# A change to a kernel

A Trainium2 kernel in raw Bass. Each change is traced through the code before it is run; then its result is given, and at the end why.

## The inputs

From the reference program:

~~~python
kernel_name = 'mk_xattn_ffn_d1_seqx_r4_f78b94'
~~~

The reference program's inputs, by name, type and shape:

~~~text
x: float32 [4, 512, 256]
ctx_1024: float32 [4, 1024, 256]
mask_BxS2_ik0: int32 [4, 1024]
L0_xattn_w_q: float32 [256, 256]
L0_xattn_w_k: float32 [256, 256]
L0_xattn_w_v: float32 [256, 256]
L0_xattn_w_o: float32 [256, 256]
L0_ffn_ln1_weight: float32 [256]
L0_ffn_ln1_bias: float32 [256]
L0_ffn_ln2_weight: float32 [256]
L0_ffn_ln2_bias: float32 [256]
L0_ffn_qkv_weight: float32 [384, 256]
L0_ffn_proj_weight: float32 [256, 256]
L0_ffn_router_weight: float32 [8, 256]
L0_ffn_moe_w1: float32 [8, 256, 512]
L0_ffn_moe_w2: float32 [8, 512, 256]
~~~

## The kernel

This version passes the check below. Parts that the changes do not touch are left out, as marked.

~~~python
import numpy as np
import concourse.bass as bass
from concourse import mybir
from contextlib import ExitStack
F32 = mybir.dt.float32
F32R = mybir.dt.float32r
BF16 = mybir.dt.bfloat16
I32 = mybir.dt.int32
U32 = mybir.dt.uint32
ALU = mybir.AluOpType
ACT = mybir.ActivationFunctionType
AX = mybir.AxisListType
P = 128
B, SQ, SK, D = 4, 512, 1024, 256
H, DK = 16, 16
KC = D // P
QT, KT = SQ // P, SK // P
NT = B * QT
# ... lines 19 to 31 left out
def attention_order():
    def maxes(quad):
        return [("max", quad, hp, qt, kh) for hp in range(2) for qt in range(QT) for kh in range(2)] + [("nm", quad), ("mxt", quad)]
    before = [("rate", 0), ("xn", 0), ("w", "q"), ("c", 0, 1), ("w", "k"), ("xT", 0), ("k", 0, 1, 0), ("k", 0, 1, 1), ("rope", 0, 1), ("c", 0, 0),
              ("q", 0, 0), ("q", 0, 1), ("rope", 0, 2), ("k", 0, 0, 0), ("k", 0, 0, 1), ("rope", 0, 0), ("w", "v"), ("w", "o"), ("rate", 1)]
# ... lines 37 to 57 left out
    def place(time):
        g = next(g for g in range(GROUPS) if begins[g + 1] > time)
        return g + (time - begins[g]) / lengths[g]
    for quad in range(1, QUADS):
        first, last = when(max(8 * (quad - 1) - LEAD, 0)), when(8 * quad - LEAD)
        todo = maxes(quad)
        timed += [(place(first + (last - first) * n / (len(todo) - 1)), j) for n, j in enumerate(todo[:-1])] + [(place(last) + 0.6, todo[-1])]
# ... lines 65 to 68 left out
        first, later = rest[:1], rest[1:]
# ... lines 70 to 77 left out
    after = [("out", QUADS - 1), ("oT", B - 1), ("oP", B - 1, 0), ("oP", B - 1, 1)]
    order = before + [j for now in steps for what, j in now if what in ("job", "finish")] + after
# ... lines 80 to 87 left out
def cross_attention(nc, ctx, io, xt, wide, narrow, values):
    order, index, before, group_steps, after = attention_order()
    def sb(name, shape, dt=F32):
        return ctx.enter_context(nc.sbuf_tensor(name, shape, dt))
    def sem(name):
        return ctx.enter_context(nc.semaphore(name))
    ident = sb("ident", [P, P])
    w_hi = {w: sb(f"w{w}_hi", [P, KC, D], F32R) for w in "qkvo"}
    w_lo = {w: sb(f"w{w}_lo", [P, KC, D], F32R) for w in "qkvo"}
# ... lines 97 to 105 left out
    xT_hi = sb("xT_hi", [P, KC, SQ], F32R)
    xT_lo = sb("xT_lo", [P, KC, SQ], F32R)
# ... lines 108 to 112 left out
    qst = [sb(f"qst{i}", [P, PAIRS, SQ], F32R) for i in range(3)]
    kst = [sb(f"kst{i}", [P, PAIRS, SK], F32R) for i in range(3)]
    mx = [sb(f"mx{i}", [P, QT, 2, 2, 2]) for i in range(2)]
    nm = sb("nm", [P, QT, 2, 2])
    mh = [sb(f"mh{i}", [P, QT, 2, 2, 2], F32R) for i in range(2)]
    mxp = sb("mxp", [8, SQ])
    vaug = [sb(f"vaug{i}", [P, KT, H, DK + 1]) for i in range(2)]
    NP = 8
    probs = sb("probs", [P, NP, SQ])
# ... lines 122 to 124 left out
    outT = sb("outT", [P, SQ])
    ones = outT[0:2, :]
    rec = sb("rec", [P, 16])
    attn = sb("attn", [P, QT, D])
    xn = attn
    aT_hi, aT_lo = xT_hi, xT_lo
    q_dram = nc.dram_tensor("q_pieces", [B, 3, 2, P, SQ], F32, kind="Internal").ap()
    k_dram = nc.dram_tensor("k_pieces", [B, R_MAX, H, SK], F32, kind="Internal").ap()
    x_in = [sem(f"x_in{b}") for b in range(B)]
    w_in = {w: sem(f"w{w}_in") for w in "qkvo"}
    ident_in, mask_in = sem("ident_in"), sem("mask_in")
    tab_in = [sem(f"tab_in{i}") for i in range(2)]
    c_in, first_in, quad_in = sem("c_in"), sem("first_in"), sem("quad_in")
    ones_set, ones_in, mask_set = sem("ones_set"), sem("ones_in"), sem("mask_set")
    shut_out = [sem(f"shut_out{b}") for b in range(B)]
    keep_in = [sem(f"keep_in{i}") for i in range(2)]
    stack_in = [sem(f"stack_in{i}") for i in range(3)]
    maxrow_in = [sem(f"maxrow_in{i}") for i in range(2)]
    turned_out = [sem(f"turned_out{i}") for i in range(3)]
    values_prepared = sem("values_prepared")
    var_set, std_set = sem("var_set"), sem("std_set")
    dve_step, pool_step = sem("dve_step"), sem("pool_step")
    pe_done, dve_done, act_done, pool_done = sem("pe_done"), sem("dve_done"), sem("act_done"), sem("pool_done")
    score_ready, exp_done, pv_done, outT_set = sem("score_ready"), sem("exp_done"), sem("pv_done"), sem("outT_set")
# ... lines 149 to 171 left out
    ring = [j for j in before if in_ring(j)]
# ... lines 173 to 183 left out
    def by_pool(j):
        return pool_done, pool_no[j]
    def by_splitter(j):
        return by_pool(j) if lo_by_pool(j) else by_dve(j)
    def by_turner(j):
        return by_dve(j) if j in BY_DVE else by_pool(j)
    def slot_of(j):
        return narrow[ring_no[j] % 3][:, :] if in_ring(j) else wide[wide_no[j] % 2]
# ... lines 192 to 203 left out
    def set_of(b, part):
        return 2 if (b, part) == (0, 2) else in_sets.index(("rope", b, part)) % 2
# ... lines 206 to 215 left out
    block = ctx.enter_context(nc.Block())
    @block.sync
    def _(sp):
        def load_x(b):
            sp.dma_start(xt[:, QT * b:QT * b + QT, :],
                         io["x"][SQ * b:SQ * b + SQ, :].rearrange("(t p) d -> p t d", p=P)).then_inc(x_in[b], 16)
        def load_context(b, g):
# ... lines 223 to 225 left out
            sp.dma_start(craw[:, :, :], io["ctxT"][:, SK * b + 512 * g:SK * b + 512 * g + 512].rearrange("(k p) t -> p k t", p=P)).then_inc(c_in, 16)
        def load_keep(b, g):
# ... lines 228 to 230 left out
            sp.dma_start(keep[n % 2][:, :].bitcast(I32), io["mask"].rearrange("(b k) p -> b (k p)", b=B)[b:b + 1, 512 * g:512 * g + 512].to_broadcast([P, 512])).then_inc(keep_in[n % 2], 16)
        def store_turned(b, part):
            sp.wait_ge(*by_turner(("rope", b, part)))
            i = set_of(b, part)
            for n, src in enumerate((turn_a, turn_a, turn_b) if part == 2 else (turn_a, turn_b, turn_a)):
                if part == 2:
                    dst = q_dram[b, n].rearrange("e p t -> p e t")
                else:
                    dst = k_dram[b, DK * n:DK * n + DK, :, 512 * part:512 * part + 512].rearrange("(e d) h t -> (d h) e t", e=2)
                sp.dma_start(dst, src[i][:, :, :]).then_inc(turned_out[i], 16)
        def stored(b, part):
            sp.wait_ge(*sets_stored(("rope", b, part)))
# ... lines 243 to 247 left out
        def load_queries(u, heads=slice(0, PAIRS)):
            b, c = divmod(u, 2)
            freed(u)
            stored(b, 2)
# ... lines 252 to 254 left out
        def load_keys(u, heads=slice(0, PAIRS)):
            b, c = divmod(u, 2)
            freed(u)
            stored(b, 0)
            stored(b, 1)
# ... lines 260 to 264 left out
        def load_table(half):
            sp.dma_start(tab[:, half, :, :], io["tab"][:, half]).then_inc(tab_in[half], 16)
# ... lines 267 to 276 left out
        sp.dma_start(turn_b[1][:, :, :], io["ctxT"][:, 0:512].rearrange("(k p) t -> p k t", p=P)).then_inc(first_in, 16)
# ... lines 278 to 280 left out
        sp.dma_start(mask_i[:, :], io["mask"]).then_inc(mask_in, 16)
# ... lines 282 to 328 left out
    def turn(engine, step, settle, b, part):
        i = set_of(b, part)
        a, z = turn_a[i], turn_b[i]
        taken = ("rope", b, part) in BY_DVE
        cos, sin = (tab[:, part % 2, n, :].unsqueeze(1).to_broadcast([P, 2, 512]) for n in range(2))
        if part < 2 and not taken:
            n = k_blocks.index(("rope", b, part))
# ... lines 336 to 339 left out
        if part < 2 or not taken:
# ... lines 341 to 345 left out
        step(engine.tensor_tensor(z[:, 1, :], z[:, 1, :], a[:, 0, :], ALU.add))
# ... lines 347 to 353 left out
    def _(pool):
        steps = [0]
        def step(ins):
            steps[0] += 1
            ins.then_inc(pool_step, 1)
        def settle():
            pool.wait_ge(pool_step, steps[0])
        nc.gpsimd.memset(ones, 1.0).then_inc(ones_set, 1)
        pool.wait_ge(ones_set, 1)
        for i in range(3):
            for r in (0, HALF):
                pool.dma_start(qst[i][r + R_MASK:r + R_MAX, :, :].bitcast(F32),
                               ones[0:1, :].unsqueeze(1).to_broadcast([1, PAIRS, 512])).then_inc(ones_in, 16)
                pool.dma_start(kst[i][r + R_MAX:r + R_ALL, :, :].rearrange("r h (a n) -> r (h a) n", n=512).bitcast(F32),
                               ones.unsqueeze(1).to_broadcast([2, 2 * PAIRS, 512])).then_inc(ones_in, 16)
        for i in range(2):
            nc.gpsimd.memset(vaug[i][:, :, :, DK:DK + 1], 1.0).then_inc(values_prepared, 1)
        for j in order:
# ... lines 372 to 383 left out
            else:
                b, part = j[1:]
                pool.wait_ge(*by_act(("q", b, 1) if part == 2 else ("k", b, part, 1)))
                pool.wait_ge(tab_in[part % 2], 16)
                if part < 2:
                    pool.wait_ge(*kept(j))
                turn(nc.gpsimd, step, settle, b, part).then_inc(pool_done, 1)
    @block.scalar
    def _(act):
        def load_weight(w):
            act.dma_start(wraw[w], io["w" + w].rearrange("(k p) n -> p k n", p=P)).then_inc(w_in[w], 16)
        load_weight("q")
        load_weight("k")
        act.dma_start(ident[:, :], io["ident"]).then_inc(ident_in, 16)
        for w in "vo":
            load_weight(w)
        def job(j):
            kind = j[0]
            if kind == "rate":
                tiles = slice(0, QT) if j[1] == 0 else slice(QT, NT)
# ... lines 404 to 418 left out
            elif kind in ("q", "k"):
                b, part, eo = (j[1], 2, j[2]) if kind == "q" else j[1:]
                block_of = ("rope", b, part)
                if set_before(block_of):
                    act.wait_ge(*sets_stored(set_before(block_of)))
                dst, src = turn_a[set_of(b, part)][:, eo, :], slot
# ... lines 425 to 438 left out
        def exponential(n):
# ... lines 440 to 442 left out
            nc.scalar.activation(probs[:, n % NP, :], narrow[ring_no["score", n] % 3][:, :], ACT.Exp, scale=DK ** -0.5).then_inc(exp_done, 1)
        def take_out(quad):
# ... lines 445 to 447 left out
            nc.scalar.activation(outT[:, :], values[:, :], ACT.Copy).then_inc(outT_set, 1)
# ... lines 449 to 452 left out
        for w in ("v", "o"):
            act.wait_ge(*by_pool(("w", w)))
# ... lines 455 to 466 left out
    def _(dve):
        steps = [0]
        def step(ins):
            steps[0] += 1
            ins.then_inc(dve_step, 1)
        def settle():
            dve.wait_ge(dve_step, steps[0])
        def statistics(i, batches):
            for b in batches:
                dve.wait_ge(x_in[b], 16)
                for t in range(QT * b, QT * b + QT):
                    step(nc.vector.bn_stats(stats[:, t, :], xt[:, t, :]))
            settle()
            tiles = slice(QT * batches[0], QT * batches[-1] + QT)
# ... lines 481 to 490 left out
        nc.vector.memset(values[:, :], 0.0).then_inc(values_prepared, 1)
        for j in order:
# ... lines 493 to 503 left out
            if kind == "xn":
# ... lines 505 to 509 left out
                for t in range(QT):
                    last = nc.vector.tensor_scalar(xn[:, t, :], xt[:, QT * b + t, :], mv[:, QT * b + t, 0:1],
                                                   rstd[:, QT * b + t:QT * b + t + 1], ALU.subtract, ALU.mult)
# ... lines 513 to 528 left out
            elif kind == "rope":
                b, part = j[1:]
                dve.wait_ge(*by_dve(("q", b, 1) if part == 2 else ("k", b, part, 1)))
                dve.wait_ge(tab_in[part % 2], 16)
                last = turn(nc.vector, step, settle, b, part)
# ... lines 534 to 547 left out
            elif kind == "max":
                quad, hp, qt, kh = j[1:]
                last = nc.vector.tensor_reduce(mx[quad % 2][:, qt, :, hp, kh], slot[:, :, :], axis=AX.X, op=ALU.max)
            elif kind == "nm":
                quad = j[1]
                dve.wait_ge(*by_dve(("max", quad, 1, QT - 1, 1)))
                step(nc.vector.tensor_reduce(nm[:, :, :, :], mx[quad % 2][:, :, :, :, :], axis=AX.X, op=ALU.max, negate=True))
# ... lines 555 to 560 left out
            elif kind == "out":
# ... lines 562 to 568 left out
                o = slot[:, 0, :].rearrange("p (q h e) -> p q h e", q=QT, e=32)
                step(nc.vector.reciprocal(rec[:, :].rearrange("p (q h e) -> p q h e", q=QT, e=1), o[:, :, :, DK:DK + 1]))
                settle()
                last = nc.vector.tensor_tensor(attn[:, :, first:first + 64].rearrange("p q (h d) -> p q h d", d=DK), o[:, :, :, 0:DK],
                                               rec[:, :].rearrange("p (q h e) -> p q h e", q=QT, e=1).to_broadcast([P, QT, 4, DK]),
                                               ALU.mult)
            elif kind == "oP":
                b, n = j[1:]
                xb = xt[:, QT * b + 2 * n:QT * b + 2 * n + 2, :]
                last = nc.vector.tensor_tensor(xb, slot[:, 0, :].rearrange("p (t d) -> p t d", d=D), xb, ALU.add)
            last.then_inc(dve_done, 1)
    @block.tensor
    def _(pe):
        pe.wait_ge(ident_in, 16)
        def product(out, left, right, part=None):
            passes = [(a, c, k) for a, c in ((0, 0), (0, 1), (1, 0)) for k in range(KC)]
            for n, (a, c, k) in enumerate(passes):
                if part is None or n // KC in part:
                    last = nc.tensor.matmul(out, left(a, k), right(c, k), start=n == 0, stop=n == len(passes) - 1)
            return last
        def weight(w, cols=slice(0, D)):
# ... lines 590 to 607 left out
        def project(j, halves):
            kind, slot = j[0], slot_of(j)
            if kind == "q":
                passes = [(0, 1), (2,)]
                for i in halves:
                    last = product(slot, weight("q", slice(P * j[2], P * j[2] + P)), transposed(slice(0, SQ)), passes[i])
# ... lines 614 to 618 left out
            elif kind == "v":
                b, g, n = j[1:]
                for i in halves:
                    last = product(slot[:, D * i:D * i + D], context(g, slice(P * (2 * n + i), P * (2 * n + i) + P)), weight("v"))
            else:
                b, n = j[1:]
                for i in halves:
                    t = 2 * n + i
                    last = product(slot[:, 0, D * i:D * i + D], transposed(slice(P * t, P * t + P)), weight("o"))
# ... lines 628 to 635 left out
        def job(j):
# ... lines 637 to 642 left out
            if kind == "xT":
                pe.wait_ge(*by_dve(("xn", j[1])))
                for k in range(KC):
                    for t in range(QT):
# ... lines 647 to 661 left out
            elif kind == "mxt":
                pe.wait_ge(*by_dve(("nm", j[1])))
                for qt in range(QT):
                    last = nc.tensor.transpose(slot[0:8, P * qt:P * qt + P],
                                               mh[j[1] % 2][:, qt, :, :, :].rearrange("p i l h -> p (i l h)").bitcast(F32), ident[:, :])
            elif kind == "out":
                pe.wait_ge(outT_set, j[1] + 1)
                for qt in range(QT):
                    last = nc.tensor.transpose(slot[:, 0, P * qt:P * qt + P], outT[:, P * qt:P * qt + P], ident[:, :])
            elif kind == "oT":
                pe.wait_ge(*by_dve(("out", 4 * j[1] + 3)))
                for k in range(KC):
                    for t in range(QT):
                        last = nc.tensor.transpose(slot[:, k, P * t:P * t + P], attn[:, t, P * k:P * k + P], ident[:, :])
            last.then_inc(pe_done, 1)
        def score(n):
# ... lines 678 to 684 left out
            nc.tensor.matmul(narrow[ring_no["score", n] % 3][:, :], kst[u % 3][r:r + R_ALL, h, P * kt:P * kt + P],
                             qst[u % 3][r:r + R_ALL, h, :], start=True, stop=True).then_inc(score_ready, 1)
        def weigh(g):
# ... lines 688 to 695 left out
            for hq in range(4):
                h = 4 * (g // 8 % 4) + hq
                last = nc.tensor.matmul(values[32 * hq:32 * hq + DK + 1, :], vaug[b % 2][:, kt, h, :], probs[:, (4 * g + hq) % NP, :],
# ... lines 699 to 717 left out
E_, F, EH = 8, 512, 4
FC = F // P
REP = H // EH
QKV = D + 2 * EH * DK
LEAST = -3.4028234663852886e38
TOKENS = B * SQ
TILES = 2 * TOKENS // P + E_ - 1
ROWS = (E_ - 1) * TOKENS + TILES * P
def latency(item):
    return {"stats": 2, "root": 1, "first": 1.3, "keep": 1.3, "moments": 3., "again": 1., "rates": 1., "norm": 3.6, "turn": 1, "qkv": 0.5, "score": 0.9 * (item[-1] + 1), "exps": 5, "shares": 3,
            "mix": 0.96 * (item[-1] + 1), "out": 0.8, "router": 2.8, "gates": 3, "rank": 0.3, "place": 2.5, "scatter": 4}[item[0]]
def second_block_order():
# ... lines 730 to 744 left out
        return [x for s in range(B) for x in (("qkv", j, s), ("score", j, s))]
    def attend(j):
        return [("exps", j), ("shares", j), ("mix", j, 0), ("keep", j)] + [("mix", j, s) for s in range(1, B)]
    def project(j):
        return turns(j, 1) + [("out", j, s) for s in range(B)]
    def end(j):
        return [("stats", j), ("root", j, 2), ("norm", j)] + turns(j, 2) + [("router", j), ("gates", j), ("rank", j), ("place", j), ("scatter", j)]
    order = moments(0) + [("first", 0)] + turns(0, 0) + merge(scores(0), moments(1)) + attend(0)
    for j in range(1, QT):
        order += merge(project(j - 1), [("first", j)]) + merge(turns(j, 0) + scores(j), end(j - 1)) + attend(j)
    order += project(QT - 1) + end(QT - 1)
    order.insert(order.index(("first", 0)) + 1, ("weights", 0))
    order.insert(order.index(("first", 0)) + 2, ("weights", 1))
    behind = [("score", 0, 1), ("score", 0, 3), ("mix", 0, 1), ("mix", 0, 3), ("out", 0, 1), ("out", 0, 3), ("score", 1, 1), ("score", 1, 3),
              ("mix", 1, 1), ("mix", 1, 3), ("out", 1, 1), ("out", 1, 3), ("score", 2, 1), ("score", 2, 3), ("mix", 2, 1), ("mix", 2, 3)]
# ... lines 760 to 766 stand in the diff
    def sb(name, shape, dt=F32):
        return ctx.enter_context(nc.sbuf_tensor(name, shape, dt))
    def sem(name):
        return ctx.enter_context(nc.semaphore(name))
    ident = sb("ident2", [P, P])
    raw = [sb("raw1", [P, KC, F]), sb("raw2", [P, FC, D])]
    router = sb("router", [P, KC, E_])
    qkvw_hi, qkvw_lo = sb("qkvw_hi", [P, KC, QKV], F32R), sb("qkvw_lo", [P, KC, QKV], F32R)
    projw_hi, projw_lo = sb("projw_hi", [P, KC, D], F32R), sb("projw_lo", [P, KC, D], F32R)
    lncol = sb("lncol", [P, 2, KC])
    lnrow = sb("lnrow", [P, 2, D])
    below = sb("below", [P, P])
# ... lines 779 to 785 stand in the diff
    var1, std1 = sb("var1", [P, QT, B]), sb("std1", [P, QT, B])
    rate1, rate2 = sb("rate1", [P, QT, B]), sb("rate2", [P, QT, B])
    mv = sb("mv2", [P, B, 2])
    varc, std, rstd = sb("varc2", [P, B]), sb("std2", [P, B]), sb("rstd2", [P, B])
    hs = [sb(f"h{i}", [P, B, D]) for i in range(2)]
    norm = sb("norm", [P, B, D])
    y2 = norm
    full = sb("full", [P, KC, 512])
    yT_hi, yT_lo = sb("yT_hi", [P, KC, 512], F32R), sb("yT_lo", [P, KC, 512], F32R)
    qkv = sb("qkv", [P, B, QKV])
    prod = [sb(f"prod{i}", [P, B, D]) for i in range(2)]
    sc = sb("sc", [P, B, B, H])
    share = sc
    top, den = (prod[i][:, 0, 0:B * H].rearrange("p (s h) -> p s h", h=H) for i in range(2))
    ao = full[:, :, :].rearrange("p k (h d) -> p (k h) d", d=D)
    stats1 = hs[1][:, 0, 0:QT * B * 6].rearrange("p (t s n) -> p t s n", t=QT, n=6)
    logits = sb("logits", [P, B, E_])
    stats = logits[:, :, 0:6]
    lmax, gsum = sb("lmax", [P, B]), sb("gsum", [P, B])
    best = sb("best", [P, B, 8])
    which = sb("which", [P, B, 8], U32)
    chosen = sb("chosen", [P, 2, B, E_])
    both = sb("both", [P, B, E_])
    counts = [sb(f"counts{i}", [P, B + 1, E_]) for i in range(2)]
# ... lines 810 to 816 stand in the diff
    found = prod[1][0:1, 0, 0:2 * TILES].rearrange("p (r n) -> p r n", r=2)
    path_banks = [narrow[2], values]
    rank_bank = narrow[0]
    xv = xt[:, :, :].rearrange("p (s t) d -> p s t d", s=B)
    weights = ((raw[0][:, :, 0:QKV], qkvw_hi, qkvw_lo), (raw[1][:, 0:KC, :], projw_hi, projw_lo))
# ... lines 822 to 828 stand in the diff
    ON_ACT = ("weights", "expert", "root", "turn", "qkv", "exps", "router")
    ON_DVE = ("weights", "moments", "again", "rates", "stats", "first", "keep", "norm", "turn", "score", "exps", "shares", "mix", "out", "router", "gates", "place")
    ON_POOL = ("expert", "score", "mix", "out")
    def alone(item):
        return item[0] in ("score", "mix") and item[2] == B - 1
    def on_dve(item):
        return item[0] in ON_DVE and not (item[0] == "turn" and item[2] == 2)
    def counted(mine):
        n, out = 0, {}
        for item in order:
            if mine(item):
                n += 1
                out[item] = n
        return out
# ... lines 843 to 850 left out
    def by_pool(item):
        return pool_done, pool_no[item]
# ... lines 853 to 859 left out
        return by_act(before_it[-1]) if before_it[-1][0] == "qkv" or (before_it[-1][0] == "turn" and before_it[-1][2] != 1) else by_dve(before_it[-1])
    def full_read(item):
        n = index[item]
        before_it = [i for i in order[:n] if i[0] == "turn" and i[2] != 1 and i[3] == item[3]]
        if not before_it:
            return None
        return by_dve(before_it[-1]) if before_it[-1][2] == 0 else by_pe(("router", before_it[-1][1]))
    products = [i for i in order if i[0] in ("score", "mix")]
    block = ctx.enter_context(nc.Block())
    @block.sync
    def _(sp):
        sp.dma_start(ident[:, :], io["ident"]).then_inc(const_in, 16)
        sp.dma_start(lncol[:, :, :], io["lncol"]).then_inc(const_in, 16)
        sp.dma_start(weights[0][0], io["wqkv"].rearrange("(k p) n -> p k n", p=P)).then_inc(raw_in[0], 16)
# ... lines 874 to 893 stand in the diff
                store(item[1])
                continue
            e, i = item[1:]
# ... lines 897 to 903 stand in the diff
        return qkv[:, s, a:a + EH * DK].rearrange("p (g r d) -> p g r d", g=EH, r=1).to_broadcast([P, EH, REP, DK])
    def by_group(a):
        return a.rearrange("p (g r d) -> p g r d", g=EH, r=REP)
    def group(g):
        return slice(0, 1) if g == 0 else slice(1, QT)
    def multiply(engine, item, buf):
        kind, j, s = item
        for t in range(s + 1):
            if kind == "score":
                last = engine.tensor_tensor(by_group(buf[:, t, :]), by_group(qkv[:, s, 0:D]), shared(j, t, D), ALU.mult)
            else:
                weight = share[:, s, t, :].rearrange("p (g r d) -> p g r d", g=EH, d=1).to_broadcast([P, EH, REP, DK])
                last = engine.tensor_tensor(by_group(buf[:, t, :]), weight, shared(j, t, D + EH * DK), ALU.mult)
        return last
    @block.gpsimd
    def _(pool):
# ... lines 920 to 928 left out
        for item in order:
# ... lines 930 to 940 left out
            elif kind == "out":
                j, s = item[1:]
                pool.wait_ge(*by_dve(item))
                nc.gpsimd.tensor_tensor(xv[:, s, j, :], xv[:, s, j, :], hs[j % 2][:, s, :], ALU.add).then_inc(pool_done, 1)
            elif kind == "scatter":
                j = item[1]
                pool.wait_ge(*by_dve(("place", j)))
                if j == 0:
                    pool.wait_ge(pad_out, 16)
                for i in range(2):
                    for s in range(B):
                        pool.indirect_dma_start(meta_dram, bass.IndirectOffsetOnAxis(rows_to[j % 2][:, i, s:s + 1], 0),
                                                meta[j % 2][:, i, s, :], None).then_inc(scattered[j % 2], 16)
    @block.scalar
    def _(act):
        for item in order:
# ... lines 957 to 973 left out
            elif kind == "turn":
                j, r, k = item[1:]
                act.wait_ge(*by_pe(item))
                if (j, r, k) == (0, 0, 0):
                    act.wait_ge(const_in, 16 * 10)
# ... lines 979 to 1005 left out
    def _(dve):
        steps = [0]
        def step(ins):
            steps[0] += 1
            ins.then_inc(dve_step, 1)
# ... lines 1011 to 1020 left out
        def normalise(tile):
# ... lines 1022 to 1025 left out
            for s in range(B):
                last = nc.vector.scalar_tensor_tensor(out=y2[:, s, :], in0=norm[:, s, :], scalar=rstd[:, s:s + 1], in1=lnrow[:, 1, :], op0=ALU.mult, op1=ALU.add)
# ... lines 1028 to 1036 left out
        for item in order:
# ... lines 1038 to 1050 left out
            elif kind == "moments":
                g = group(item[1])
                tiles = [(t, s) for t in range(g.start, g.stop) for s in range(B)]
                for t, s in tiles:
                    step(nc.vector.bn_stats(stats1[:, t, s, :], xv[:, s, t, :]))
# ... lines 1056 to 1076 left out
            elif kind == "first":
# ... lines 1078 to 1080 left out
                if j > 1:
                    dve.wait_ge(*by_pe(("turn", j - 2, 2, 1)))
                    dve.wait_ge(y_out, 16 * (j - 1))
                for s in range(B):
                    last = nc.vector.tensor_scalar(norm[:, s, :], xv[:, s, j, :], mv1[:, j, s, 0:1], rate2[:, j, s:s + 1], ALU.subtract, ALU.mult)
            elif kind == "keep":
                j = item[1]
                if j > 1:
                    dve.wait_ge(*by_pool(("out", j - 2, B - 1)))
                for s in range(B):
                    last = nc.vector.tensor_scalar(hs[j % 2][:, s, :], xv[:, s, j, :], mv1[:, j, s, 0:1], rate1[:, j, s:s + 1], ALU.subtract, ALU.mult)
            elif kind == "norm":
                j = item[1]
                dve.wait_ge(*by_act(("root", j, 2)))
                dve.wait_ge(*by_pe(("turn", min(j + 1, QT - 1), 0, 1)))
                if j > 0:
                    dve.wait_ge(*by_pe(("turn", j - 1, 2, 1)))
                    dve.wait_ge(y_out, 16 * j)
                else:
                    dve.wait_ge(const_in, 16 * 10)
# ... lines 1101 to 1108 left out
            elif kind == "score":
# ... lines 1110 to 1115 left out
                else:
                    dve.wait_ge(*by_pool(item))
                last = nc.vector.tensor_reduce(sc[:, s, 0:s + 1, :], buf[:, 0:s + 1, :].rearrange("p t (h d) -> p t h d", h=H),
                                               axis=AX.X, op=ALU.add)
            elif kind == "exps":
                j = item[1]
                if j > 0:
                    dve.wait_ge(*by_pool(("mix", j - 1, B - 2)))
                step(nc.vector.tensor_reduce(top[:, :, :], sc[:, :, :, :].rearrange("p s t h -> p s h t"), axis=AX.X, op=ALU.max))
                settle()
                last = nc.vector.tensor_tensor(share[:, :, :, :], sc[:, :, :, :], top[:, :, :].unsqueeze(2).to_broadcast([P, B, B, H]), ALU.subtract)
            elif kind == "shares":
                dve.wait_ge(*by_act(("exps", item[1])))
                step(nc.vector.tensor_reduce(den[:, :, :], share[:, :, :, :].rearrange("p s t h -> p s h t"), axis=AX.X, op=ALU.add))
# ... lines 1130 to 1133 left out
            elif kind == "mix":
# ... lines 1135 to 1139 left out
                else:
                    dve.wait_ge(*by_pool(item))
# ... lines 1142 to 1145 left out
                else:
                    last = nc.vector.tensor_reduce(ao[:, s, :], buf[:, 0:s + 1, :].rearrange("p t c -> p c t"), axis=AX.X, op=ALU.add)
            elif kind == "out":
# ... lines 1149 to 1151 left out
                last = nc.vector.tensor_tensor(h, path_banks[bank(item)][:, 0:D], h, ALU.add)
            elif kind == "router":
                dve.wait_ge(*by_pe(item))
                lv = path_banks[0][:, 0:B * E_].rearrange("p (s e) -> p s e", e=E_)
                step(nc.vector.tensor_reduce(lmax[:, :], lv, axis=AX.X, op=ALU.max))
                settle()
                last = nc.vector.tensor_tensor(logits[:, :, :], lv, per_tile(lmax[:, :]), ALU.subtract)
            elif kind == "gates":
# ... lines 1160 to 1163 left out
                step(nc.vector.tensor_reduce(gsum[:, :], logits[:, :, :], axis=AX.X, op=ALU.add))
# ... lines 1165 to 1178 left out
                last = nc.vector.tensor_tensor(both[:, :, :], chosen[:, 0, :, :], chosen[:, 1, :, :], ALU.add)
            elif kind == "place":
# ... lines 1181 to 1183 left out
                if j > 1:
                    dve.wait_ge(scattered[j % 2], 16 * 8 * (j // 2))
                ranks, totals = (rank_bank[:, B * E_ * i:B * E_ * (i + 1)].rearrange("p (s e) -> p s e", e=E_) for i in range(2))
                for s in range(B):
                    step(nc.vector.tensor_tensor(now[:, s + 1, :], now[:, s, :], totals[:, s, :], ALU.add))
                    settle()
                step(nc.vector.tensor_copy(after[:, 0, :], now[:, B, :]))
                step(nc.vector.tensor_tensor(pos[:, :, :], ranks, now[:, 0:B, :], ALU.add))
                settle()
                step(nc.vector.tensor_tensor(pos[:, :, :], pos[:, :, :], over_tiles(region[:, :]), ALU.add))
                settle()
                for i in range(2):
                    step(nc.vector.tensor_tensor(chosen[:, i, :, :], chosen[:, i, :, :], pos[:, :, :], ALU.mult))
                settle()
                step(nc.vector.tensor_reduce(posf[:, :, :], chosen[:, :, :, :], axis=AX.X, op=ALU.add))
# ... lines 1199 to 1205 stand in the diff
                settle()
            last.then_inc(dve_done, 1)
        n = counts[QT % 2][0:1, 0, :]
        dve.wait_ge(dve_done, own)
        step(nc.vector.tensor_scalar_add(tiles_f[:, :], n, P - 1.0))
        settle()
        step(nc.vector.tensor_copy(tiles_i[:, :], tiles_f[:, :]))
        settle()
        step(nc.vector.tensor_scalar(tiles_i[:, :], tiles_i[:, :], 7, None, ALU.arith_shift_right))
        settle()
        step(nc.vector.tensor_copy(tiles_f[:, :], tiles_i[:, :]))
        settle()
        step(nc.vector.tensor_tensor(upto[:, :, :], upto[:, :, :], tiles_f[:, :].unsqueeze(1).to_broadcast([1, E_, E_]), ALU.mult))
        settle()
        step(nc.vector.tensor_reduce(ends[:, :], upto[:, :, :], axis=AX.X, op=ALU.add))
        step(nc.vector.tensor_scalar(stride[:, :], tiles_f[:, 0:E_ - 1], -1.0 * P, 1.0 * TOKENS, ALU.mult, ALU.add))
        settle()
        step(nc.vector.tensor_tensor(before[:, :, :], steps39[:, :].unsqueeze(2).to_broadcast([1, TILES, E_ - 1]),
                                     ends[:, 0:E_ - 1].unsqueeze(1).to_broadcast([1, TILES, E_ - 1]), ALU.is_ge))
        settle()
        step(nc.vector.tensor_reduce(found[:, 0, :], before[:, :, :], axis=AX.X, op=ALU.add))
        settle()
        step(nc.vector.tensor_tensor(before[:, :, :], before[:, :, :], stride[:, :].unsqueeze(1).to_broadcast([1, TILES, E_ - 1]), ALU.mult))
        settle()
        step(nc.vector.tensor_reduce(found[:, 1, :], before[:, :, :], axis=AX.X, op=ALU.add))
        settle()
        step(nc.vector.scalar_tensor_tensor(out=found[:, 1, :], in0=steps39[:, :], scalar=1.0 * P, in1=found[:, 1, :], op0=ALU.mult, op1=ALU.add))
        settle()
        nc.vector.tensor_copy(table[:, :, :], found[:, :, :]).then_inc(table_set, 1)
        dve.wait_ge(table_set, 1)
    @block.tensor
    def _(pe):
        pe.wait_ge(const_in, 16 * 10)
# ... lines 1239 to 1244 left out
        for item in order:
# ... lines 1246 to 1260 left out
            elif kind == "out":
                j, s = item[1:]
                pe.wait_ge(*by_dve(("turn", j, 1, 1)))
                last = product(dst[:, 0:D], yT_hi, yT_lo, slice(P * s, P * s + P), projw_hi, projw_lo)
# ... lines 1265 to 1267 left out
                pe.wait_ge(router_in, 16)
                for s in range(B):
                    for k in range(KC):
                        last = nc.tensor.matmul(dst[:, E_ * s:E_ * s + E_], full[:, k, P * s:P * s + P], router[:, k, :], start=k == 0, stop=k == KC - 1)
            elif kind == "rank":
                j = item[1]
                pe.wait_ge(*by_dve(("gates", j)))
                if j > 0:
                    pe.wait_ge(*by_dve(("place", j - 1)))
                chosen_by = both[:, :, :].rearrange("p s e -> p (s e)")
                nc.tensor.matmul(rank_bank[:, 0:B * E_], below[:, :], chosen_by, start=True, stop=True)
                last = nc.tensor.matmul(rank_bank[:, B * E_:2 * B * E_], every[:, :].to_broadcast([P, P]), chosen_by, start=True, stop=True)
            else:
                continue
            last.then_inc(pe_done, 1)
# ... lines 1283 to 1301 stand in the diff
    down_banks = [narrow[2][:, 0:D], values[:, 0:D]]
    ident_in, blank = sem("ident_in3"), sem("blank")
    row_in = [sem(f"row_in{i}") for i in range(LISTS)]
# ... lines 1305 to 1311 stand in the diff
        sp.dma_start(ident[:, :], io["ident"]).then_inc(ident_in, 16)
# ... lines 1313 to 1323 stand in the diff
            nc.gpsimd.memset(y[i][:, :], 0.0).then_inc(blank, 1)
        pool.wait_ge(blank, SLOTS)
        def gather(n):
            pool.wait_ge(row_in[n % LISTS], 16 * (n // LISTS + 1))
            if n >= SLOTS:
                pool.wait_ge(y_turned, n - SLOTS + 1)
            pool.indirect_dma_start(y[n % SLOTS][:, :], None, y_dram, bass.IndirectOffsetOnAxis(row[n % LISTS][:, 0:1], 0),
# ... lines 1331 to 1340 stand in the diff
            if n + AHEAD < TILES:
                gather(n + AHEAD)
            add(n)
    @block.scalar
    def _(act):
        def split_y(n):
            act.wait_ge(y_turned, n + 1)
            if n >= 2:
                act.wait_ge(up_done, n - 1)
            nc.scalar.activation(yT_hi[n % 2][:, :, :], y_banks[n % 2], ACT.Copy).then_inc(y_hi_set, 1)
        def gelu(n):
            act.wait_ge(up_done, n + 1)
            if n >= 2:
                act.wait_ge(h_turned, n - 1)
# ... lines 1355 to 1361 left out
        for n in range(TILES + 1):
            if n < TILES:
                if n > 0:
                    split_h(n - 1)
                if n + 1 < TILES:
                    split_y(n + 1)
                gelu(n)
            else:
                split_h(n - 1)
    @block.vector
    def _(dve):
        def split_y(n):
            dve.wait_ge(y_hi_set, n + 1)
            nc.vector.tensor_tensor(yT_lo[n % 2][:, :, :], y_banks[n % 2], yT_hi[n % 2][:, :, :].bitcast(F32), ALU.subtract).then_inc(y_lo_set, 1)
        def split_h(n):
            dve.wait_ge(h_hi_set, n + 1)
            nc.vector.tensor_tensor(hT_lo[n % 2][:, :, :], h_banks[n % 2], hT_hi[n % 2][:, :, :].bitcast(F32), ALU.subtract).then_inc(h_lo_set, 1)
# ... lines 1379 to 1385 stand in the diff
            if 1 <= n <= TILES:
                split_h(n - 1)
            if n + 1 < TILES:
# ... lines 1389 to 1394 stand in the diff
        def turn_y(n):
            pe.wait_ge(y_in[n % SLOTS], 16 * (n // SLOTS + 1))
            if n >= 2:
                pe.wait_ge(y_lo_set, n - 1)
            for k in range(KC):
                last = nc.tensor.transpose(y_banks[n % 2][:, k, :], y[n % SLOTS][:, P * k:P * k + P], ident[:, :])
            last.then_inc(y_turned, 1)
        def up(n):
            e = pe.value_load(table[0:1, 0, n:n + 1], min_val=0, max_val=E_ - 1)
            pe.wait_ge(y_lo_set, n + 1)
            if n >= 2:
                pe.wait_ge(gelu_set, n - 1)
            for i, (a, w) in enumerate(((yT_hi, w1_hi), (yT_hi, w1_lo), (yT_lo, w1_hi))):
                for k in range(KC):
                    last = nc.tensor.matmul(up_banks[n % 2], a[n % 2][:, k, :], w[:, bass.ds(e, 1), k, :].rearrange("p e n -> p (e n)"),
# ... lines 1410 to 1419 left out
        def down(n, e):
# ... lines 1421 to 1423 left out
            for i, (a, w) in enumerate(((hT_hi, w2_hi), (hT_hi, w2_lo), (hT_lo, w2_hi))):
                for f in range(FC):
                    last = nc.tensor.matmul(down_banks[n % 2], a[n % 2][:, f, :], w[:, bass.ds(e, 1), f, :].rearrange("p e n -> p (e n)"),
# ... lines 1427 to 1430 left out
        for n in range(TILES + 2):
            if n < TILES:
                experts[n] = up(n)
            if n >= 2:
                down(n - 2, experts.pop(n - 2))
            if 1 <= n <= TILES:
                turn_h(n - 1)
            if n + 1 < TILES:
                turn_y(n + 1)
def tables():
    inv = 1.0 / np.float32(10000.0) ** (np.arange(0, DK, 2, dtype=np.float32) / DK)
    ang = np.arange(SK, dtype=np.float32)[:, None] * inv.astype(np.float32)[None, :]
    c, s = (np.repeat(v.T, P // (DK // 2), axis=0) for v in (np.cos(ang), np.sin(ang)))
    turn = np.stack([c, s], axis=1).reshape(P, 2, 2, 512).transpose(0, 2, 1, 3)
# ... lines 1445 to 1454 stand in the diff
        xt = ctx.enter_context(nc.sbuf_tensor("xt", [P, NT, D], F32))
        wide = [ctx.enter_context(nc.psum_tensor(f"wide{i}", [P, 2, 512], F32)) for i in range(2)]
        narrow = [ctx.enter_context(nc.psum_tensor(f"narrow{i}", [P, 512], F32)) for i in range(3)]
        values = ctx.enter_context(nc.psum_tensor("values", [P, 512], F32))
        with ExitStack() as part:
            cross_attention(nc, part, io, xt, wide, narrow, values)
        w1 = [ctx.enter_context(nc.sbuf_tensor(f"w1_{n}", [P, E_, KC, F], F32R)) for n in ("hi", "lo")]
# ... lines 1462 to 1473 stand in the diff
    a = {k: np.asarray(v) for k, v in inputs.items()}
    T = np.ascontiguousarray
    arrays = {
        "x": T(a["x"].reshape(B * SQ, D)),
        "ctxT": T(a["ctx_1024"].reshape(B * SK, D).T),
        "mask": T(a["mask_BxS2_ik0"].reshape(B * KT, P)),
        **{"w" + w: T(a["L0_xattn_w_" + w].reshape(2, PAIRS, 2, DK // 2, 2, D).transpose(5, 4, 3, 0, 2, 1).reshape(D, D)) for w in "qk"},
        **{"w" + w: T(a["L0_xattn_w_" + w].T) for w in "vo"},
        "wqkv": T(a["L0_ffn_qkv_weight"].T),
        "wproj": T(a["L0_ffn_proj_weight"].T),
        "router": T(a["L0_ffn_router_weight"].T),
        "w1": T(a["L0_ffn_moe_w1"]),
        "w2": T(a["L0_ffn_moe_w2"]),
        "lncol": T(np.stack([a["L0_ffn_ln1_weight"], a["L0_ffn_ln1_bias"]]).reshape(2, KC, P).transpose(2, 0, 1)),
        "lnrow": T(np.stack([a["L0_ffn_ln2_weight"], a["L0_ffn_ln2_bias"]])),
# ... lines 1489 to 1491 left out
    io = {n: nc.dram_tensor("in_" + n, v.shape, mybir.dt.from_np(v.dtype), kind="ExternalInput").ap() for n, v in arrays.items()}
    out = nc.dram_tensor("out", (B * SQ, D), F32, kind="ExternalOutput").ap()
    program(nc, io, out)
    r = _run(nc, [{"in_" + n: v for n, v in arrays.items()}], core_ids=[0])
    return r.results[0]["out"].reshape(B, SQ, D)
~~~

## The check

Each version is built for the chip and then run in the instruction-level simulator with its race detector on. The run must end, and the outputs must be finite and agree with the reference within bounds. A version can fail by a data race, a semaphore race, a deadlock, NaN or inf, wrong values, a read of memory that it has not written, or a refusal by the build. The simulator fills memory that was never written with NaN and refuses most reads of bytes that still belong to an earlier tile.

## Change 1, to the kernel above

~~~diff
--- before.py
+++ after.py
@@ -760,7 +760,7 @@
     for n, item in enumerate(behind):
         order.insert(order.index(item) + 1, ("expert", n // 2, n % 2))
     return order
-def second_block(nc, ctx, io, xt, wide, narrow, values, w1, w2, y_dram, meta_dram, acc_dram, table):
+def second_block(nc, ctx, io, xt, wide, narrow, values, w1, w2, y_dram, meta_dram, table):
     order = second_block_order()
     index = {item: n for n, item in enumerate(order)}
     (w1_hi, w1_lo), (w2_hi, w2_lo) = w1, w2
@@ -779,7 +779,7 @@
     every = sb("every", [P, 1])
     iota = sb("iota", [P, E_])
     region = sb("region", [P, E_])
-    tokid = sb("tokid", [P, QT, B], U32)
+    tokid = sb("tokid", [P, 2, QT, B], U32)
     steps39 = sb("steps39", [1, TILES])
     upto = sb("upto", [1, E_, E_])
     mv1 = sb("mv1", [P, QT, B, 2])
@@ -810,7 +810,7 @@
     pos = sb("pos", [P, B, E_])
     posf = sb("posf", [P, 2, B])
     rows_to = [sb(f"rows_to{i}", [P, 2, B], U32) for i in range(2)]
-    meta = [sb(f"meta{i}", [P, 2, B, 2], U32) for i in range(2)]
+    meta = [sb(f"meta{i}", [P, 2, B, 3], U32) for i in range(2)]
     tiles_i, tiles_f, ends = sb("tiles_i", [1, E_], I32), sb("tiles_f", [1, E_]), sb("ends", [1, E_])
     before = prod[0][0:1, :, :].rearrange("p s d -> p (s d)")[:, 0:TILES * (E_ - 1)].rearrange("p (n e) -> p n e", e=E_ - 1)
     stride = sb("stride", [1, E_ - 1])
@@ -822,7 +822,7 @@
     pe_done, act_done, dve_done, pool_done = sem("pe_done2"), sem("act_done2"), sem("dve_done2"), sem("pool_done2")
     dve_step = sem("dve_step2")
     const_in, router_in, raw_in = sem("const_in2"), sem("router_in"), [sem("raw1_in"), sem("raw2_in")]
-    y_out, sum_out, pad_out = sem("y_out"), sem("sum_out"), sem("pad_out")
+    y_out, pad_out = sem("y_out"), sem("pad_out")
     scattered = [sem(f"scattered{i}") for i in range(2)]
     table_set = sem("table_set")
     ON_PE = ("turn", "qkv", "out", "router", "rank")
@@ -874,20 +874,17 @@
         sp.dma_start(weights[1][0], io["wproj"].rearrange("(k p) n -> p k n", p=P)).then_inc(raw_in[1], 16)
         for tile, name in ((iota, "iota"), (region, "region"), (below, "below"), (every, "every")):
             sp.dma_start(tile[:, :], io[name]).then_inc(const_in, 16)
-        sp.dma_start(tokid[:, :, :], io["tokid"]).then_inc(const_in, 16)
+        sp.dma_start(tokid[:, :, :, :], io["tokid"]).then_inc(const_in, 16)
         sp.dma_start(steps39[:, :], io["steps39"]).then_inc(const_in, 16)
         sp.dma_start(upto[:, :, :], io["upto"]).then_inc(const_in, 16)
         sp.dma_start(lnrow[:, :, :], io["lnrow"].unsqueeze(0).to_broadcast([P, 2, D])).then_inc(const_in, 16)
         sp.dma_start(router[:, :, :], io["router"].rearrange("(k p) n -> p k n", p=P)).then_inc(router_in, 16)
         sp.dma_start(meta_dram, io["padrows"]).then_inc(pad_out, 16)
-        rows = acc_dram[0:TOKENS, :].rearrange("(s t p) d -> t p s d", s=B, p=P)
         y_rows = y_dram.rearrange("(s t p) d -> t p s d", s=B, p=P)
         done = []
         def store(j):
             sp.wait_ge(*by_dve(("norm", j)))
             sp.dma_start(y_rows[j], y2[:, :, :]).then_inc(y_out, 16)
-            sp.wait_ge(*by_pool(("out", j, B - 1)))
-            sp.dma_start(rows[j], xv[:, :, j, :]).then_inc(sum_out, 16)
         todo = [i for i in order if i[0] in ("expert", "norm")]
         for item in todo:
             if item[0] == "norm":
@@ -897,7 +894,7 @@
             sp.wait_ge(*(by_dve(("weights", i)) if e == 0 else by_pool(("expert", e - 1, i))))
             sp.dma_start(raw[i][:, :, :], io[("w1", "w2")[i]][e].rearrange("(k p) n -> p k n", p=P)).then_inc(raw_in[i], 16)
         sp.wait_ge(y_out, 16 * QT)
-        sp.wait_ge(sum_out, 16 * QT)
+        sp.wait_ge(*by_pool(("out", QT - 1, B - 1)))
         for i in range(2):
             sp.wait_ge(scattered[i], 16 * 8 * QT // 2)
     def shared(j, s, a):
@@ -1199,7 +1196,8 @@
                 settle()
                 step(nc.vector.tensor_copy(rows_to[j % 2][:, :, :], posf[:, :, :]))
                 for i in range(2):
-                    step(nc.vector.tensor_copy(meta[j % 2][:, i, :, 0], tokid[:, j, :]))
+                    step(nc.vector.tensor_copy(meta[j % 2][:, i, :, 0], tokid[:, 0, j, :]))
+                    step(nc.vector.tensor_copy(meta[j % 2][:, i, :, 2], tokid[:, i, j, :]))
                     last = nc.vector.tensor_copy(meta[j % 2][:, i, :, 1].bitcast(F32), best[:, :, i])
                     if i == 0:
                         step(last)
@@ -1283,19 +1281,20 @@
 AHEAD = 3
 SLOTS = 4
 LISTS = 8
-def experts_block(nc, ctx, io, wide, narrow, values, w1, w2, y_dram, meta_dram, acc_dram, table, out):
+def experts_block(nc, ctx, io, xt, wide, narrow, values, w1, w2, y_dram, meta_dram, part_dram, table, out):
     (w1_hi, w1_lo), (w2_hi, w2_lo) = w1, w2
     def sb(name, shape, dt=F32):
         return ctx.enter_context(nc.sbuf_tensor(name, shape, dt))
     def sem(name):
         return ctx.enter_context(nc.semaphore(name))
     ident = sb("ident3", [P, P])
-    row = [sb(f"row{i}", [P, 2], U32) for i in range(LISTS)]
+    row = [sb(f"row{i}", [P, 3], U32) for i in range(LISTS)]
     y = [sb(f"y{i}", [P, D]) for i in range(SLOTS)]
     yT_hi, yT_lo = ([sb(f"y_{n}{i}", [P, KC, P], F32R) for i in range(2)] for n in ("hi", "lo"))
     act_out = [sb(f"gelu{i}", [P, F]) for i in range(2)]
     hT_hi, hT_lo = ([sb(f"h_{n}{i}", [P, FC, P], F32R) for i in range(2)] for n in ("hi", "lo"))
     res = [sb(f"res{i}", [P, D]) for i in range(SLOTS)]
+    parts = [sb(f"part{s}", [P, 2, QT, D]) for s in range(B)]
     y_banks = [wide[0][:, i, 0:D].rearrange("p (k t) -> p k t", k=KC) for i in range(2)]
     up_banks = [wide[1][:, i, :] for i in range(2)]
     h_banks = [narrow[i][:, :].rearrange("p (f t) -> p f t", f=FC) for i in range(2)]
@@ -1305,7 +1304,8 @@
     y_in = [sem(f"y_in{i}") for i in range(SLOTS)]
     y_turned, up_done, h_turned, down_done = sem("y_turned"), sem("up_done"), sem("h_turned"), sem("down_done")
     y_hi_set, y_lo_set, gelu_set, h_hi_set, h_lo_set, res_set = (sem(n) for n in ("y_hi_set", "y_lo_set", "gelu_set", "h_hi_set", "h_lo_set", "res_set"))
-    added, stored = sem("added"), sem("stored")
+    added = [sem(f"added{i}") for i in range(SLOTS)]
+    part_in, summed, total_set, stored = [sem(f"part_in{s}") for s in range(B)], sem("summed"), sem("total_set"), sem("stored")
     block = ctx.enter_context(nc.Block())
     @block.sync
     def _(sp):
@@ -1313,11 +1313,17 @@
         for n in range(TILES):
             start = sp.value_load(table[0:1, 1, n:n + 1], min_val=0, max_val=ROWS - P)
             if n >= LISTS:
-                sp.wait_ge(added, 16 * (n - LISTS + 1))
+                sp.wait_ge(added[n % SLOTS], 16 * ((n - LISTS) // SLOTS + 1))
             sp.dma_start(row[n % LISTS][:, :], meta_dram[bass.ds(start, P), :]).then_inc(row_in[n % LISTS], 16)
-        sp.wait_ge(added, 16 * TILES)
-        sp.dma_start(out, acc_dram[0:TOKENS, :]).then_inc(stored, 16)
-        sp.wait_ge(stored, 16)
+        for i in range(SLOTS):
+            sp.wait_ge(added[i], 16 * len(range(i, TILES, SLOTS)))
+        for s in range(B):
+            for i in range(2):
+                sp.dma_start(parts[s][:, i, :, :], part_dram[TOKENS * i + SQ * s:TOKENS * i + SQ * s + SQ, :].rearrange("(t p) d -> p t d", p=P)).then_inc(part_in[s], 16)
+        for s in range(B):
+            sp.wait_ge(total_set, s + 1)
+            sp.dma_start(out[SQ * s:SQ * s + SQ, :].rearrange("(t p) d -> p t d", p=P), parts[s][:, 0, :, :]).then_inc(stored, 16)
+        sp.wait_ge(stored, 16 * B)
     @block.gpsimd
     def _(pool):
         for i in range(SLOTS):
@@ -1331,10 +1337,7 @@
                                     bounds_check=TOKENS - 1, oob_is_err=False).then_inc(y_in[n % SLOTS], 16)
         def add(n):
             pool.wait_ge(res_set, n + 1)
-            if n > 0:
-                pool.wait_ge(added, 16 * n)
-            pool.indirect_dma_start(acc_dram, bass.IndirectOffsetOnAxis(row[n % LISTS][:, 0:1], 0), res[n % SLOTS][:, :], None,
-                                    compute_op=ALU.add).then_inc(added, 16)
+            pool.indirect_dma_start(part_dram, bass.IndirectOffsetOnAxis(row[n % LISTS][:, 2:3], 0), res[n % SLOTS][:, :], None).then_inc(added[n % SLOTS], 16)
         for n in range(AHEAD):
             gather(n)
         for n in range(TILES):
@@ -1379,7 +1382,7 @@
         def weigh(n):
             dve.wait_ge(down_done, n + 1)
             if n >= SLOTS:
-                dve.wait_ge(added, 16 * (n - SLOTS + 1))
+                dve.wait_ge(added[n % SLOTS], 16 * (n // SLOTS))
             nc.vector.tensor_scalar(res[n % SLOTS][:, :], down_banks[n % 2], row[n % LISTS][:, 1:2].bitcast(F32), None, ALU.mult).then_inc(res_set, 1)
         split_y(0)
         for n in range(TILES + 2):
@@ -1389,6 +1392,11 @@
                 split_y(n + 1)
             if n >= 2:
                 weigh(n - 2)
+        for s in range(B):
+            dve.wait_ge(part_in[s], 32)
+            nc.vector.tensor_tensor(parts[s][:, 0, :, :], parts[s][:, 0, :, :], parts[s][:, 1, :, :], ALU.add).then_inc(summed, 1)
+            dve.wait_ge(summed, s + 1)
+            nc.vector.tensor_tensor(parts[s][:, 0, :, :], parts[s][:, 0, :, :], xt[:, QT * s:QT * s + QT, :], ALU.add).then_inc(total_set, 1)
     @block.tensor
     def _(pe):
         pe.wait_ge(ident_in, 16)
@@ -1445,10 +1453,11 @@
     rows = np.arange(P, dtype=np.float32)
     experts = np.arange(E_, dtype=np.float32)
     token = np.arange(P)[:, None, None] + P * np.arange(QT)[None, :, None] + SQ * np.arange(B)[None, None, :]
-    unused = np.stack([TOKENS + np.arange(ROWS) % P, np.zeros(ROWS, dtype=np.int64)], axis=1)
+    place = np.arange(ROWS) % P
+    unused = np.stack([TOKENS + place, 0 * place, 2 * TOKENS + place], axis=1)
     return {"tab": np.ascontiguousarray(turn), "ident": np.eye(P, dtype=np.float32), "iota": np.tile(experts, (P, 1)),
             "region": np.tile(TOKENS * experts, (P, 1)), "below": (rows[:, None] < rows[None, :]).astype(np.float32),
-            "every": np.ones((P, 1), dtype=np.float32), "tokid": token.astype(np.uint32), "steps39": np.arange(TILES, dtype=np.float32)[None, :],
+            "every": np.ones((P, 1), dtype=np.float32), "tokid": np.stack([token, token + TOKENS], axis=1).astype(np.uint32), "steps39": np.arange(TILES, dtype=np.float32)[None, :],
             "upto": (experts[None, :, None] >= experts[None, None, :]).astype(np.float32), "padrows": unused.astype(np.uint32)}
 def program(nc, io, out):
     with ExitStack() as ctx:
@@ -1462,12 +1471,12 @@
         w2 = [ctx.enter_context(nc.sbuf_tensor(f"w2_{n}", [P, E_, FC, D], F32R)) for n in ("hi", "lo")]
         table = ctx.enter_context(nc.sbuf_tensor("table", [1, 2, TILES], I32))
         y_dram = nc.dram_tensor("y_rows", [TOKENS, D], F32, kind="Internal").ap()
-        meta_dram = nc.dram_tensor("meta_rows", [ROWS, 2], U32, kind="Internal").ap()
-        acc_dram = nc.dram_tensor("acc_rows", [TOKENS + P, D], F32, kind="Internal").ap()
+        meta_dram = nc.dram_tensor("meta_rows", [ROWS, 3], U32, kind="Internal").ap()
+        part_dram = nc.dram_tensor("part_rows", [2 * TOKENS + P, D], F32, kind="Internal").ap()
         with ExitStack() as part:
-            second_block(nc, part, io, xt, wide, narrow, values, w1, w2, y_dram, meta_dram, acc_dram, table)
+            second_block(nc, part, io, xt, wide, narrow, values, w1, w2, y_dram, meta_dram, table)
         with ExitStack() as part:
-            experts_block(nc, part, io, wide, narrow, values, w1, w2, y_dram, meta_dram, acc_dram, table, out)
+            experts_block(nc, part, io, xt, wide, narrow, values, w1, w2, y_dram, meta_dram, part_dram, table, out)
 def kernel(**inputs):
     import concourse.bacc as _bacc
     from concourse.bass_utils import run_bass_kernel_spmd as _run
~~~

### Trace

1. Hunks in order.
 - The `second_block` signature drops `acc_dram`.
 - `tokid` becomes [P,2,QT,B] and each `meta[i]` [P,2,B,3].
 - `sum_out` goes. The `tokid` load gets a fourth slice.
 - `store(j)` loses the copy of `xv` to `acc_dram` and its `by_pool(("out", j, B - 1))` wait. One such wait, for j = QT-1, goes at the end.
 - `place` writes a third column of `meta`.
 - `experts_block` takes `xt` and `part_dram`, `row` is [P,3], and four `parts` tiles appear.
 - `added` becomes four semaphores; `part_in[s]`, `summed` and `total_set` are new.
 - The row-load waits, the final loads and stores, `add` and `weigh` change, and a DVE sum loop is added.
 - The tables for `tokid` and `padrows`, the DRAM tensors and the calls follow.

2. Shapes. `token` is (128,4,4), and stacking on axis 1 gives (128,2,4,4), matching `tokid`. `padrows` is (ROWS,3), matching `meta_dram`. `const_in` still gets ten loads. Both calls match their signatures.

3. Space in `second_block`. The outer tiles are `xt` 16384, `w1` 65536, `w2` 65536 and `table` 312 bytes, 147768 in all.
 - From `ident2` to `mv`/`rstd`: 512+8192+64+6144+4096+16+2048+512+4+32+32+128+156+256+128+256+80 = 22656.
 - From `hs` to `sc`: 8192+4096+4096+8192+6144+8192+1024 = 39936.
 - From `logits` to `stride`: 128+32+256+256+128+320+128+32+64+192+96+28 = 1660.
 The sum is 212020, growth 128. The Trainium skill's SBUF page gives about 208 KiB usable, 212992 bytes. Rounding each tile up to 32 bytes adds about 140, which still fits.

4. Space in `experts_block`. 512+96+4096+4096+4096+8192+4096+32768 = 57952, and with the outer tiles 205720. This leaves about 7 KiB.

5. `place`. Per i, two stepped copies write columns 0 and 2 (the first from `tokid[:, 0, j, :]`, the second from `tokid[:, i, j, :]`), then column 1 is written. Largest id 4095, exact through fp32. `dve_done` is put on the last copy; VectorE is strict FIFO, so the new copies precede it. Reuse at j=2 waits `scattered[0]` at 128, which is eight scatters of 16. All three columns are written before the scatter of [P,3].

6. Removed waits. Did `sum_out` protect anything else? Its DMA only read `xv`, and that read is gone. SP now waits for the last `out` on `pool_done` before the block ends. Pool's increments for earlier `out` items lie before it, so `xt` is final when the next block reads it. SP's expert loads keep their own `by_pool(("expert", e - 1, i))` waits, so no guard on `raw` is lost.

7. Index values. For a real row, column 2 is token + i*2048, at most 4095. For a pad row it is 4096 to 4223, and `part_dram` has 4224 rows. Gathers still use column 0 with `bounds_check=TOKENS - 1`. Pad rows keep weight 0, and `y` was set to zero first, so their result is a finite 0. Every token has two entries, so rows 0 to 4095 are all written before the loads.

8. `added`, first trips. `add(0..3)` each use their own semaphore. `weigh(4)` waits `added[0]` at 16, and `add(4)` waits `res_set` at 5, so `add(4)` is issued only after `add(0)` is complete. For n=38 the wait is 16*9 on `added[2]`, for tiles 2, 6, ..., 34. At most one scatter per semaphore is in flight, so no value can be reached by a mixture.

9. Row slots. n=8 waits `added[0]` at 16, which is `add(0)`, the last reader of `row[0]`. n=38 waits `added[2]` at 16*(30//4+1)=128, which covers tile 30. Could this block? Gather 8 is issued in Pool's trip 5, after `add(4)`, so no cycle forms. The final waits are 160, 160, 160 and 144, matching 10, 10, 10 and 9 tiles.

10. Scatter against scatter. The old `pool.wait_ge(added, 16 * n)` is gone, so tiles n and n+1 may be in flight together. Real rows are disjoint: a (token, choice) pair occurs once. Pad rows are not: column 2 is 4096 + row % 128 for every tile. All 39 tiles run, and at least the tail or two partial tiles will often pad the same rows. The skill's DMA page says two DMAs on one queue are not ordered in their writes. So two unordered writes to rows 4096 to 4223 are possible. Each stores zero, and nothing reads those rows: the loads stop at 2*TOKENS. The result cannot depend on the order; whether it is reported as a race depends on data-dependent addresses.

11. A neighbouring fact bears on that. The eight `meta_dram` scatters per j go out on the Pool queue with no wait between them and pass. An unordered pair of indirect writes to one tensor is therefore not refused as such; only the actual row overlap differs here, which those scatters do not have. This leaves the point open.

12. Final sum. `part_in[s]` reaches 32 with both loads. The first add increments `summed`, and `dve.wait_ge(summed, s + 1)` orders the second. `total_set` at s+1 releases the store of `parts[s][:, 0]`. `stored` is awaited at 64. Both SBUF inputs start at partition 0. `xt[:, QT * s:QT * s + QT, :]` matches output rows SQ*s + 128t + p, and the total is the residual plus two weighted experts, as before.

13. Weighing. Shapes, space, counts, residual and coverage all close. The riskiest access is the pair of scatters into shared pad rows. It changes no result, as `part_dram[TOKENS * i + SQ * s:...]` never reads them, and only a detector that resolves indirect rows would object. A pass is the likelier forecast, with a data race as the alternative.

Verdict before the run: it passes the check (chance of passing: 66 in 100).

### Result

The version failed with a data race.

~~~text
RaceCondition: Single-core race (core 0)
WRITE(part_rows) without proper synchronization with prior op WRITE(part_rows) that updates added3 to 144, but this WRITE only waited on added3 >= 128. Both are SDMA packets (numbered per (queue, engine) ring, over the whole run, in the order their producers registered them): prior is packet #118 on SWDGE queue 0 (qPoolDynamic) engine 10; current is packet #119 on SWDGE queue 0 (qPoolDynamic) engine 10: same ring (engine 10), but no packet from #118 up to (not including) #119 carries DMB or WB, and a bit on the later packet itself orders nothing before it. Remedy: DMB or WB on the earlier pack [cut]
Prior Instruction I-9124 :  PL DMACopy out=[dt.float32@part_rows_set:[[256, 4224], [1, 256]]] in=[dt.float32@res3_set:[[256, 128], [1, 256]], dt.uint32@row3_set+2:[[3, 128], [1, 1]], R[Pool_last_index_9122]] queue=qPoolDynamic mode=Copy oob_is_err=True cce_op=AluOpType.bypass single_packet=False ant_dge_precooked=False  update:S[added3]+=16
Current Instruction I-9128 :  PL DMACopy out=[dt.float32@part_rows_set:[[256, 4224], [1, 256]]] in=[dt.float32@res0_set:[[256, 128], [1, 256]], dt.uint32@row4_set+2:[[3, 128], [1, 1]], R[Pool_last_index_9126]] queue=qPoolDynamic mode=Copy oob_is_err=True cce_op=AluOpType.bypass single_packet=False ant_dge_precooked=False  update:S[added0]+=16
~~~

## Trying a fix

Step 10 found this overlap. The prior write, added3 to 144, is tile 35; the current one, from res0 and row4, is tile 36. Both fill pad rows 4096 to 4223. The cut remedy would order them; distinct pad destinations keep the scatters overlapped.

~~~diff
--- before.py
+++ after.py
@@ -1455,5 +1455,5 @@
     token = np.arange(P)[:, None, None] + P * np.arange(QT)[None, :, None] + SQ * np.arange(B)[None, None, :]
     place = np.arange(ROWS) % P
-    unused = np.stack([TOKENS + place, 0 * place, 2 * TOKENS + place], axis=1)
+    unused = np.stack([TOKENS + place, 0 * place, 2 * TOKENS + np.arange(ROWS)], axis=1)
     return {"tab": np.ascontiguousarray(turn), "ident": np.eye(P, dtype=np.float32), "iota": np.tile(experts, (P, 1)),
             "region": np.tile(TOKENS * experts, (P, 1)), "below": (rows[:, None] < rows[None, :]).astype(np.float32),
@@ -1473,5 +1473,5 @@
         y_dram = nc.dram_tensor("y_rows", [TOKENS, D], F32, kind="Internal").ap()
         meta_dram = nc.dram_tensor("meta_rows", [ROWS, 3], U32, kind="Internal").ap()
-        part_dram = nc.dram_tensor("part_rows", [2 * TOKENS + P, D], F32, kind="Internal").ap()
+        part_dram = nc.dram_tensor("part_rows", [2 * TOKENS + ROWS, D], F32, kind="Internal").ap()
         with ExitStack() as part:
             second_block(nc, part, io, xt, wide, narrow, values, w1, w2, y_dram, meta_dram, table)
~~~

The 39 tiles read disjoint 128-row windows of meta_dram, so pad destinations never repeat, and real destinations stay below 4096. The largest index is 4096 + 19328 - 1 = 23423, inside part_rows, which grows to about 24 MB of DRAM; SBUF is unchanged. The final loads still read only rows 0 to 4095. Remaining risk is a second race behind this one or a limit on the larger tensor, both less likely than a pass. Chance of passing: 88 in 100.

The patched version passed the check.

The run confirms that distinct pad destinations remove the overlap and that no second fault follows; the patched version was not run on a chip. The patch cures the fault for the check and keeps the scatters overlapped, at the price of a larger `part_rows`. "Both fill pad rows 4096 to 4223" says more than the message does: it shows overlapping writes, not that either tile writes all 128 rows.

## Why change 1 failed

Two writes to the same DRAM bytes need an order even inside one ring, where a later write is not ordered after an earlier one; the message applies that rule, and the Trainium skill's DMA page agrees. Before the change, `pool.wait_ge(added, 16 * n)` supplied that order for every pair of scatters. A chip's output would not be harmed: pad rows hold finite results times 0, and the final loads stop at row 4095 (not run).

On a chip. Only the checker objects to this; by the code and the pages no harm to the result on a chip follows (not run).

The trace in hindsight. Step 10 reached the place: "two unordered writes to rows 4096 to 4223 are possible". Step 11 then softened it with the `meta_dram` scatters, while admitting that they lack the overlap. They go to distinct rows, so their passing says nothing about overlapping ones.

Step 13, "A pass is the likelier forecast", let the harmless values decide, though the check fails on unordered writes to the same DRAM rows, whatever values they store. It named "a detector that resolves indirect rows" as the danger, but gave no ground for expecting one that does not.

Step 10 did not count the padding: 39 × 128 − 4096 = 896 pad slots over 128 rows, whatever the routing. `weigh(n)` waits only for the scatter four tiles back, so neighbouring tiles are unordered. In the patched version each pad slot has a row of its own, so that missing order no longer matters.

Step 7's "`y` was set to zero first" holds only for a slot's first use; afterwards a skipped row likely keeps an older, finite row, and weight 0 still gives zero. The byte sums of steps 3 and 4 recount correctly.

To carry over. When a change removes the wait between successive indirect scatters, check the padding indices as well as the real ones. Scatters that share pad rows and that no wait orders are an unordered write pair even if nothing reads those rows, and the race check judges addresses, not values.
